# A change to a kernel

A Trainium2 kernel in raw Bass for eight cores. Each change is traced through the code before it is run; then its result is given, and at the end why.

## The inputs

From the reference program:

~~~python
kernel_name = 'mk_decoder_preln_d1_seqx_r8_0b6122'
~~~

The reference program's inputs, by name, type and shape, before any split over the cores:

~~~text
x: float32 [4, 256, 128]
ctx_1024: float32 [4, 1601, 128]
L0_attn_P_q: float32 [16, 128, 64]
L0_attn_P_k: float32 [16, 128, 64]
L0_attn_P_v: float32 [16, 128, 64]
L0_attn_P_o: float32 [16, 128, 64]
L0_xattn_Wq: float32 [128, 1024]
L0_xattn_bq: float32 [1024]
L0_xattn_Wk: float32 [128, 1024]
L0_xattn_bk: float32 [1024]
L0_xattn_Wv: float32 [128, 1024]
L0_xattn_bv: float32 [1024]
L0_xattn_Wo: float32 [1024, 128]
L0_xattn_bo: float32 [128]
L0_xattn_ln_gamma: float32 [128]
L0_xattn_ln_beta: float32 [128]
L0_ffn_w_gate: int32 [384, 128]
L0_ffn_w_up: int32 [384, 128]
L0_ffn_w_down: int32 [128, 384]
~~~

## The kernel

This version passes the check below. Parts that the changes do not touch are left out, as marked.

~~~python
from contextlib import ExitStack
import concourse.bass as bass
from concourse import mybir
ALU = mybir.AluOpType
ACT = mybir.ActivationFunctionType
AX = mybir.AxisListType
F32 = mybir.dt.float32
F32R = mybir.dt.float32r
BF16 = mybir.dt.bfloat16
I32 = mybir.dt.int32
EPS = 1e-5
MASKED = -1e30
CORES = 8
P = 128
def decoder_layer(nc, x, mask, ctx_t, ctx_k, pq, pk, pv, po, wq, bq_t, wk_t, bk_t, wv_t, bv_t, wo, bo, gamma, beta,
                  w_gate_t, w_up_t, w_down_t, out):
    SQ, D = x.shape
    SK = ctx_t.shape[1]
    HV = pv.shape[1]
    DK = 64
    H = HV // DK
    NP = H // 2
    KT = -(-SK // P)
    KL = SK - (KT - 1) * P
    FT = KT - 1
    SKP = SK + SK % 2
    BANK = 512
    CUTS = (0, BANK, 2 * BANK, 2 * BANK + (SK - 2 * BANK) // 4 * 2, SK)
    CH = len(CUTS) - 1
    HID = w_gate_t.shape[1]
    HT = HID // P
    TEMP = 1.0 / float(DK) ** 0.5
    SHARP = float(DK) ** 0.5
    GROUPS = H // 4
    with ExitStack() as ctx:
        def sb(name, shape, dt=F32):
            return ctx.enter_context(nc.sbuf_tensor(name, shape, dt))
        def pb(name, shape):
            return ctx.enter_context(nc.psum_tensor(name, shape, F32))
        def sem(name):
            return ctx.enter_context(nc.semaphore(name))
        w_pq, w_pk, w_pv = sb("w_pq", [P, HV]), sb("w_pk", [P, HV]), sb("w_pv", [P, HV])
        w_po = sb("w_po", [P, NP, D])
        w_wq = sb("w_wq", [P, HV])
        w_wk = sb("w_wk", [P, NP, D])
        w_wv = sb("w_wv", [P, NP, D])
        w_wo = sb("w_wo", [P, NP, D])
        bq_t8 = sb("bq_t8", [P, NP])
        bq_c, bk_c, bv_c = sb("bq_c", [P, NP]), sb("bk_c", [P, NP]), sb("bv_c", [P, NP])
        bo_row, gamma_all, beta_all = sb("bo_row", [P, D]), sb("gamma_all", [P, D]), sb("beta_all", [P, D])
        gate_int, up_int = sb("gate_int", [P, HID], I32), sb("up_int", [P, HID], I32)
        down_int = sb("down_int", [P, HT, D], I32)
        mask_in = sb("mask_in", [P, SQ])
        ctx_raw = sb("ctx_raw", [P, SKP])
        keys_raw = sb("keys_raw", [P, KT, D])
        ident = sb("ident", [P, P])
        ident_b = sb("ident_b", [P, P], BF16)
        mask_b = sb("mask_b", [P, 2, SQ], BF16)
        warm = sb("warm", [P, P], BF16)
        nhalf = sb("nhalf", [P, 2])
        bk_heads, bq_heads = sb("bk_heads", [P, NP, 2]), sb("bq_heads", [P, 2])
        wq_turned, w_qk, kq_bias = sb("wq_turned", [P, P]), sb("w_qk", [P, 2, P]), sb("kq_bias", [P, 2])
# ... lines 63 to 74 left out
        sq_sum, var3, rstd3 = sb("sq_sum", [P, 1]), sb("var3", [P, 1]), sb("rstd3", [P, 1])
        xt0, xt1, xt2 = sb("xt0", [P, SQ]), sb("xt1", [P, P]), sb("xt2", [P, P])
        stats, mv, var, rstd = sb("stats", [P, 2, 6]), sb("mv", [P, 2, 2]), sb("var", [P, 2]), sb("rstd", [P, 2])
        y, fin = sb("y", [P, D]), sb("fin", [P, D])
# ... lines 79 to 94 left out
        qf_raw = h_all[:, :, :, :].rearrange("p k c n -> p (k c) n")
        ks = w_vo[:, :, :].rearrange("p h d -> p (h d)").rearrange("p (c n) -> p c n", n=SQ)
        qk_prod = probs[:, 1, 0:HV].rearrange("p (c n) -> p c n", c=NP)
        o_self = probs[:, 0, 0:HV]
        o_self_t = probs[:, 1, 0:HV].rearrange("p (c n) -> p c n", c=NP)
        ps_s = pb("ps_s", [P, 4, 512])
        ps_t = [pb("ps_t0", [P, 512]), pb("ps_t1", [P, 512])]
        ps_zy = pb("ps_zy", [P, 2, 512])
        ps_z, ps_y = ps_zy[:, 0, :], ps_zy[:, 1, :]
        x_got, mask_got = sem("x_got"), sem("mask_got")
        pq_got, pk_got, pv_got, po_got = sem("pq_got"), sem("pk_got"), sem("pv_got"), sem("po_got")
        wq_got, wk_got, wv_got, wo_got = sem("wq_got"), sem("wk_got"), sem("wv_got"), sem("wo_got")
        ctx_got, keys_got = sem("ctx_got"), sem("keys_got")
        bias_got, rows_got, ffn_got = sem("bias_got"), sem("rows_got"), sem("ffn_got")
        ident_done, identb_done = sem("ident_done"), sem("identb_done")
        mask_done = sem("mask_done")
        ones_done, pad_done, bk_done, bv_done = sem("ones_done"), sem("pad_done"), sem("bk_done"), sem("bv_done")
        ks1_done, ctxhi_done, ctx_split, keyshi_done, keys_split = (sem(n) for n in ("ks1_done", "ctxhi_done", "ctx_split", "keyshi_done",
                                                                            "keys_split"))
        ffn_scaled, spare_done = sem("ffn_scaled"), sem("spare_done")
        dve_step, pool_step = sem("dve_step"), sem("pool_step")
        var_done, rstd_done = sem("var_done"), sem("rstd_done")
        xn0_done, xt0_mm, warm_done, xt0_dve = sem("xn0_done"), sem("xt0_mm"), sem("warm_done"), sem("xt0_dve")
        xn_done, xt_mm, xt_cp = sem("xn_done"), sem("xt_mm"), sem("xt_cp")
        qs_mm, ks_mm, qs_done, ks_done = sem("qs_mm"), sem("ks_mm"), sem("qs_done"), sem("ks_done")
        xt0_act, prod_done, diag_mm = sem("xt0_act"), sem("prod_done"), sem("diag_mm")
        gap_done, ediag_done = sem("gap_done"), sem("ediag_done")
        logit_mm, nmax_done, es_done = sem("logit_mm"), sem("nmax_done"), sem("es_done")
        vs_mm, os_done, ot_mm, ot_cp, ys_mm, x1_done = (sem(n) for n in ("vs_mm", "os_done", "ot_mm",
                                                                                  "ot_cp", "ys_mm", "x1_done"))
        wqt_mm, wqt_cp, wqk_mm, wqk_cp = sem("wqt_mm"), sem("wqt_cp"), sem("wqk_mm"), sem("wqk_cp")
        fold_mm, vo_cp, bo_mm, bo_done = sem("fold_mm"), sem("vo_cp"), sem("bo_mm"), sem("bo_done")
        qc_mm, qc_act, qc_dve = sem("qc_mm"), sem("qc_act"), sem("qc_dve")
        g1_done = sem("g1_done")
        t_mm, t_done = sem("t_mm"), sem("t_done")
        qf_mm, qfhi_done, qflo_done = sem("qf_mm"), sem("qfhi_done"), sem("qflo_done")
        s_mm, ebias_done, exp_done = sem("s_mm"), sem("ebias_done"), sem("exp_done")
        pt_mm, pthi_done, ptlo_done = sem("pt_mm"), sem("pthi_done"), sem("ptlo_done")
        av_mm, z_cp, zlast_cp, y_mm, y_added = (sem(n) for n in ("av_mm", "z_cp", "zlast_cp", "y_mm", "y_added"))
# ... lines 134 to 140 left out
        QF_PARTS = [(0, 0, 1), (1, 0, 1), (0, 1, 3), (1, 1, 3), (0, 4, 4), (1, 4, 4)]
        def qf_bank(part):
            return ps_t[part][:, :] if part < 2 else ps_zy[:, part % 2, :]
        def qf_part(part):
            a, p0, n = QF_PARTS[part]
            src = qf_bank(part)[:, 0:n * P].rearrange("p (c n) -> p c n", n=P)
            heads = slice(2 * p0 + a, 2 * (p0 + n - 1) + a + 1, 2)
            return src, qf_hi[:, heads, :], qf_lo[:, heads, :]
        def qf_parts_for(h):
            return max(i + 1 for i, (a, p0, n) in enumerate(QF_PARTS) if a == h % 2 and p0 <= h // 2 < p0 + n)
        def logit_bank(g):
            banks = (ps_zy[:, :, :], ps_s[:, 0:2, :], ps_s[:, 2:4, :], ps_zy[:, :, :])[g]
            return banks.rearrange("p a (j n) -> p a j n", j=2)
        def key_bank(n):
            return (ps_s[:, 2, :], ps_s[:, 3, :], ps_t[0][:, :], ps_t[1][:, :])[n]
        def turned(first, n=1):
            bank, col = ((ps_s[:, 0, :], first * P) if first < 4 else (ps_s[:, 1, :], (first - 4) * P) if first < 6
                         else (ps_s[:, 3, :], (first - 6) * P))
            return bank[:, col:col + n * P]
        def up_bank(c):
            return (ps_s[:, 3, :], ps_z, ps_y)[c]
        def vo_bank(n, a):
            return (ps_s[:, a, :], ps_zy[:, a, :])[n]
        def y_last(a):
            return (ps_z, ps_s[:, 2, :])[a][:, 0:P]
        def chunk_width(c):
            return CUTS[c + 1] - CUTS[c]
        WARM, LEAD_WARM = 42, 4
        DIAG = ps_t[0][:, 0:H]
        Y_SELF = ps_s[:, 2, 0:P]
        WQ_TURN = ps_s[:, 3, 3 * P:4 * P]
        FIRST_ORDER = (2, 0, 1, 3)
        TAIL_WARM = 13
        TG = -(-KT // 4)
        def group_tiles(g):
            return range(4 * g, min(4 * g + 4, KT))
        def tile_keys(i):
            return P if i < FT else KL
        def turned_group(u, g):
            j, a, n = u // 2, u % 2, tile_keys(4 * g)
            tiles = slice(group_tiles(g).start, group_tiles(g).stop)
            src = ps_t[g % 2][0:n, 0:len(group_tiles(g)) * P].rearrange("p (i q) -> p i q", q=P)
            return src, pt_hi[0:n, j % 2, tiles, a, :], pt_lo[0:n, j % 2, tiles, a, :]
        def chunks_for(g):
            return min(c + 1 for c in range(CH) if CUTS[c + 1] >= min((4 * g + 4) * P, SK))
        @block.sync
        def _(sp):
            def load(s, dst, src):
                sp.dma_start(dst, src).then_inc(s, 16)
            load(x_got, x_in[:, :, :], x.rearrange("(t p) d -> p t d", p=P))
            load(mask_got, mask_in[:, :], mask)
            load(pq_got, w_pq[:, :], pq)
            load(pk_got, w_pk[:, :], pk)
            load(ctx_got, ctx_raw[:, 0:SK], ctx_t)
            load(pv_got, w_pv[:, :], pv)
            load(bias_got, bq_c[:, :], bq_t)
            load(bias_got, bk_c[:, :], bk_t)
            load(bias_got, bv_c[:, :], bv_t)
            load(wq_got, w_wq[:, :], wq)
            load(po_got, w_po[:, :, :], po.rearrange("(c p) d -> p c d", p=P))
            load(wv_got, w_wv[:, :, :], wv_t)
            load(wo_got, w_wo[:, :, :], wo.rearrange("(c p) d -> p c d", p=P))
            load(wk_got, w_wk[:, :, :], wk_t)
            load(keys_got, keys_raw[:, 0:FT, :], ctx_k[0:FT * P].rearrange("(i p) d -> p i d", p=P))
            load(keys_got, keys_raw[0:KL, FT, :], ctx_k[FT * P:SK])
            load(rows_got, bo_row[:, :], bo.partition_broadcast(P))
            load(rows_got, gamma_all[:, :], gamma.partition_broadcast(P))
            load(rows_got, beta_all[:, :], beta.partition_broadcast(P))
            load(ffn_got, gate_int[:, :], w_gate_t)
            load(ffn_got, up_int[:, :], w_up_t)
            load(ffn_got, down_int[:, :, :], w_down_t.rearrange("(c p) d -> p c d", p=P))
            sp.wait_ge(fin_done, 1)
            sp.dma_start(out, fin[:, :]).then_inc(out_put, 16)
            sp.wait_ge(out_put, 16)
        @block.gpsimd
        def _(pool):
            steps = [0]
            def then(ins):
                steps[0] += 1
                ins.then_inc(pool_step, 1)
                pool.wait_ge(pool_step, steps[0])
            def inverse_root(k, t=0):
                pool.wait_ge(var_done, k + 1)
                pool.tensor_tensor(rstd[:, t:t + 1], var[:, t:t + 1], nhalf[:, 0:1], ALU.pow).then_inc(rstd_done, 1)
                pool.wait_ge(rstd_done, k + 1)
            then(pool.memset(nhalf[:, :], -0.5))
            then(pool.memset(ident[:, :], 0.0))
            pool.affine_select(out=ident[:, :], in_=ident[:, :], compare_op=ALU.not_equal, fill=1.0, base=0,
                               pattern=[[-1, P]], channel_multiplier=1).then_inc(ident_done, 1)
            pool.wait_ge(ident_done, 1)
            pool.tensor_copy(ident_b[:, :], ident[:, :]).then_inc(identb_done, 1)
            pool.wait_ge(identb_done, 1)
            then(pool.memset(head_ones[:, :], 0.0))
            then(pool.memset(head_ones[0:DK, 0:1], 1.0))
            pool.memset(head_ones[DK:P, 1:2], 1.0).then_inc(ones_done, 1)
            pool.wait_ge(ones_done, 1)
            then(pool.memset(bk_heads[:, :, :], 0.0))
            then(pool.memset(bq_heads[:, :], 0.0))
            pool.memset(ctx_raw[:, SK:SKP], 0.0).then_inc(pad_done, 1)
            pool.wait_ge(pad_done, 1)
            inverse_root(0)
            inverse_root(1, 1)
            def own_products(k):
                half = slice(k * NP // 2, (k + 1) * NP // 2)
                pool.wait_ge(qs_done, k + 1)
                pool.wait_ge(ks_done, 2 * k + 1)
                pool.wait_ge(ks1_done, 1)
                pool.tensor_tensor(qk_prod[:, half, :], qs[:, half, :], ks[:, half, 0:P], ALU.mult).then_inc(prod_done, 1)
                pool.wait_ge(prod_done, k + 1)
            def context_rest(k):
                cols = slice(CUTS[k], CUTS[k + 1] if k < CH - 1 else SKP)
                pool.tensor_tensor(ctx_lo[:, cols], ctx_raw[:, cols], ctx_hi[:, cols].bitcast(F32),
                                   ALU.subtract).then_inc(ctx_split, 1)
                pool.wait_ge(ctx_split, k + 1)
# ... lines 255 to 262 left out
            for a in range(2):
                rows = slice(a * DK, (a + 1) * DK)
                then(pool.tensor_copy(bq_heads[rows, a:a + 1], bq_c[rows, 0:1]))
            then(pool.tensor_copy(bk_heads[0:DK, :, 0], bk_c[0:DK, :]))
            then(pool.tensor_copy(bk_heads[DK:P, :, 1], bk_c[DK:P, :]))
            pool.tensor_scalar(bq_t8[:, :], bq_c[:, :], TEMP, None, ALU.mult).then_inc(bk_done, 1)
            pool.wait_ge(bk_done, 1)
            inverse_root(2)
            pool.wait_ge(xn_done, 1)
            pool.wait_ge(keys_got, 32)
            for k, (rows, tiles) in enumerate(((P, slice(0, FT)), (KL, slice(FT, KT)))):
                pool.tensor_copy(keys_hi[0:rows, tiles, :], keys_raw[0:rows, tiles, :]).then_inc(keyshi_done, 1)
                pool.wait_ge(keyshi_done, k + 1)
# ... lines 276 to 306 left out
        def _(pe):
            def fold_values(first, last):
                for p in range(first, last):
                    for a in range(2):
                        rows = slice(a * DK, (a + 1) * DK)
                        mm = pe.matmul(vo_bank(p // 4, a)[:, p % 4 * P:(p % 4 + 1) * P], w_wv[rows, p, :],
                                       w_wo[rows, p, :], start=True, stop=True)
                    mm.then_inc(fold_mm, 1)
            def value_bias(room):
                pe.wait_ge(bv_done, 1)
                pe.matmul(room, ones[:, :], bv_wo[:, 0, :], start=True, stop=True).then_inc(bo_mm, 1)
            def keep_warm(n, bank):
                for _k in range(n):
                    pe.matmul(bank, ident_b[:, :], mask_b[:, :, :].rearrange("p j n -> p (j n)"), start=True,
                              stop=True)
            def stay_warm(n, bank):
                for _k in range(n):
                    pe.matmul(bank[:, 0:P], warm[:, :], warm[:, :], start=True, stop=True)
            pe.wait_ge(warm_done, 1)
            stay_warm(WARM, ps_t[1])
            pe.wait_ge(ident_done, 1)
            def mask_logits(bank):
                pe.matmul(bank.rearrange("p j n -> p (j n)"), ident_b[:, :],
                          mask_b[:, :, :].rearrange("p j n -> p (j n)"), start=True, stop=False)
            def self_q(n):
                for p in range(4 * n, 4 * n + 4):
                    mm = pe.matmul(ps_t[n][:, (p % 4) * P:(p % 4 + 1) * P], w_pq[:, p * P:(p + 1) * P], xt0[:, 0:P],
                                   start=True, stop=True)
                mm.then_inc(qs_mm, 1)
            def self_k(n):
                for p in range(2 * n, 2 * n + 2):
                    dst, cols = key_bank(n)[:, (p % 2) * SQ:(p % 2 + 1) * SQ], slice(p * P, (p + 1) * P)
                    mm = pe.matmul(dst, w_pk[:, cols], xt0[:, :], start=True, stop=True)
                mm.then_inc(ks_mm, 1)
            def logits(g):
                banks = logit_bank(g)
                for j in range(2):
                    p = 2 * g + j
                    for a in range(2):
                        rows = slice(a * DK, (a + 1) * DK)
                        mm = pe.matmul(banks[:, a, j, :], qs[rows, p, :], ks[rows, p, :], start=False, stop=(j == 1))
                        if j == 1:
                            mm.then_inc(logit_mm, 1)
            def masks(g):
                for a in range(2):
                    mask_logits(logit_bank(g)[:, a])
            def diagonal(k):
                pe.wait_ge(ones_done, 1)
                pe.wait_ge(prod_done, k + 1)
                for p in range(k * NP // 2, (k + 1) * NP // 2):
                    mm = pe.matmul(DIAG[:, 2 * p:2 * p + 2], qk_prod[:, p, :], head_ones[:, :], start=True, stop=True)
                mm.then_inc(diag_mm, 1)
            def values(n):
                pe.wait_ge(pv_got, 16)
                pe.wait_ge(qs_done, n + 1)
                pe.matmul(ps_t[1 - n][:, :], xt0[:, 0:P], w_pv[:, n * BANK:(n + 1) * BANK], start=True,
                          stop=True).then_inc(vs_mm, 1)
            def turn_input(t):
                pe.wait_ge(xn0_done, t + 1)
                pe.transpose(ps_s[:, 3 - t, 0:P], xn0[:, t, :], ident[:, :]).then_inc(xt0_mm, 1)
            pe.wait_ge(identb_done, 1)
            pe.wait_ge(mask_done, 1)
            masks(0)
            turn_input(0)
            masks(1)
            turn_input(1)
            pe.wait_ge(pq_got, 16)
            pe.wait_ge(xt0_dve, 1)
            self_q(0)
            self_q(1)
            pe.wait_ge(pk_got, 16)
            pe.wait_ge(xt0_act, 1)
            self_k(0)
            self_k(1)
            pe.wait_ge(qs_done, 1)
            pe.wait_ge(ks_done, 1)
            logits(0)
            self_k(2)
            pe.wait_ge(ks1_done, 1)
            logits(1)
            pe.wait_ge(qs_done, 2)
            self_k(3)
            masks(2)
            pe.wait_ge(ks_done, 2)
            diagonal(0)
            logits(2)
            pe.wait_ge(es_done, 4)
            masks(3)
            pe.wait_ge(ks_done, 3)
            logits(3)
            values(0)
            pe.wait_ge(gap_done, 1)
            diagonal(1)
            def turn_self(c):
                return pe.transpose(turned(c), o_self[:, c * P:(c + 1) * P], ident[:, :])
            def project_self(c):
                return pe.matmul(Y_SELF, o_self_t[:, c, :], w_po[:, c, :], start=False, stop=(c == NP - 1))
            pe.wait_ge(es_done, 12)
            pe.wait_ge(wq_got, 16)
            pe.transpose(WQ_TURN, w_wq[:, 0:P], ident[:, :]).then_inc(wqt_mm, 1)
            pe.wait_ge(os_done, 1)
            for c in range(4):
                mm = turn_self(c)
            mm.then_inc(ot_mm, 1)
            pe.wait_ge(gap_done, 2)
            values(1)
            pe.matmul(Y_SELF, ident[:, :], x_in[:, 0, :], start=True, stop=False)
            pe.wait_ge(po_got, 16)
            pe.wait_ge(ot_cp, 1)
            project_self(0)
            project_self(1)
            pe.wait_ge(os_done, 2)
            turn_self(4)
            turn_self(5).then_inc(ot_mm, 1)
            project_self(2)
            pe.wait_ge(wqt_cp, 1)
            pe.wait_ge(os_done, 3)
            turn_self(6)
            turn_self(7).then_inc(ot_mm, 1)
            project_self(3)
            pe.wait_ge(ot_cp, 2)
            project_self(4)
            project_self(5)
            pe.wait_ge(ot_cp, 3)
            project_self(6)
            project_self(7).then_inc(ys_mm, 1)
            pe.wait_ge(es_done, H)
            pe.wait_ge(wqt_cp, 1)
            pe.wait_ge(wk_got, 16)
            pe.wait_ge(bk_done, 1)
            for a in range(2):
                rows = slice(a * DK, (a + 1) * DK)
                pe.matmul(ps_zy[:, a, 0:P], wq_turned[rows, :], w_wk[rows, 0, :], start=True, stop=True)
            pe.matmul(ps_y[:, P:P + 2], w_wk[:, 0, :], bq_heads[:, :], start=True, stop=True).then_inc(wqk_mm, 1)
# ... lines 441 to 444 left out
            fold_values(4, 6)
            def cross_q(first, last, bank):
                for p in range(first, last):
                    mm = pe.matmul(bank[:, (p - first) * P:(p - first + 1) * P], w_wq[:, p * P:(p + 1) * P], xt1[:, :],
                                   start=True, stop=True)
                mm.then_inc(qc_mm, 1)
            def fold_queries(part):
                _a, p0, n = QF_PARTS[part]
                for j in range(n):
                    for a in range(2):
                        rows = slice(a * DK, (a + 1) * DK)
                        mm = pe.matmul(qf_bank(part + a)[:, j * P:(j + 1) * P], w_wk[rows, p0 + j, :],
                                       q_c[rows, p0 + j, :], start=True, stop=True)
                        if j == n - 1:
                            mm.then_inc(qf_mm, 1)
            def bk_share(first, last, bank):
                for p in range(first, last):
                    mm = pe.matmul(bank[:, 2 * (p - first):2 * (p - first) + 2], q_c[:, p, :], bk_heads[:, p, :],
                                   start=True, stop=True)
                mm.then_inc(t_mm, 1)
# ... lines 465 to 479 left out
            def turn(u, g):
                pe.wait_ge(exp_done, CH * u + chunks_for(g))
                if TG * u + g >= 2:
                    pe.wait_ge(ptlo_done, TG * u + g - 1)
                for i in group_tiles(g):
                    n = tile_keys(i)
                    mm = pe.transpose(ps_t[g % 2][0:n, (i % 4) * P:(i % 4 + 1) * P], probs[:, u % 2, i * P:i * P + n],
                                      ident[:, :])
                mm.then_inc(pt_mm, 1)
            def context_sum(j, s, z, first, last):
                i, k = divmod(s, 3)
                n = tile_keys(i)
                c = keys_lo if k == 2 else keys_hi
                pt = pt_lo if k == 1 else pt_hi
                return pe.matmul(z, c[0:n, i, :], pt[0:n, j % 2, i, :, :].rearrange("p a n -> p (a n)"),
                                 start=first, stop=last)
            def weigh(j, first, last):
                if first == 0 < last:
                    pe.wait_ge(ptlo_done, TG * (2 * j + 2) - 1)
# ... lines 499 to 509 left out
            def project(j):
                pe.wait_ge(z_cp, j + 1)
                pe.wait_ge(vo_cp, 4)
                pe.wait_ge(y_added, j + 1)
                for a in range(2):
                    mm = pe.matmul(ps_y[:, a * P:(a + 1) * P], z_sb[:, j % 2, a, :], w_vo[:, 2 * j + a, :],
                                   start=True, stop=True)
                mm.then_inc(y_mm, 1)
            AV_STEPS = 3 * KT
            AV_CUTS = (0, 3, 6, 18, 18, 21, 25, AV_STEPS, AV_STEPS)
            pe.wait_ge(xn_done, 1)
            pe.transpose(ps_t[0][:, 0:P], xn1[:, :], ident[:, :]).then_inc(xt_mm, 1)
            fold_values(6, NP)
            pe.wait_ge(xt_cp, 1)
# ... lines 524 to 540 left out
            for u in range(H):
                j = u // 2 - 1
                def some(k):
                    if j >= 0:
                        weigh(j, AV_CUTS[4 * (u % 2) + k], AV_CUTS[4 * (u % 2) + k + 1])
# ... lines 546 to 569 left out
                else:
# ... lines 571 to 587 left out
                    for s in range(3 * FT, AV_STEPS):
                        mm = context_sum(last, s, z_last, False, s == AV_STEPS - 1)
                    mm.then_inc(av_mm, 1)
                    for a in range(2):
                        pe.wait_ge(zlast_cp, a + 1)
                        pe.matmul(y_last(a), z_sb[:, last % 2, a, :], w_vo[:, 2 * last + a, :], start=True,
                                  stop=True).then_inc(y_mm, 1)
                    keep_warm(TAIL_WARM, ps_s[:, 1, :])
            pe.wait_ge(x2c_done, 1)
            pe.transpose(ps_t[0][:, 0:P], x2c[:, :], ident[:, :]).then_inc(xt2_mm, 1)
            pe.wait_ge(ffn_scaled, 3)
            pe.wait_ge(xt2_cp, 1)
# ... lines 600 to 607 left out
            for c in range(HT):
                if c < HT - 1:
                    pe.wait_ge(ht_cp, c + 1)
                else:
                    pe.wait_ge(htlast_cp, 1)
                mm = pe.matmul(ps_t[1][:, 0:P], h_t[:, c, :], down_w[:, c, :], start=(c == 0), stop=(c == HT - 1))
            mm.then_inc(down_mm, 1)
        @block.scalar
        def _(act):
            def copy_vo(first, last, a):
                bank = vo_bank(first // 4, a)
                act.activation(w_vo[:, slice(2 * first + a, 2 * last + a - 1, 2), :],
                               bank[:, 0:(last - first) * P].rearrange("p (c n) -> p c n", n=P),
                               ACT.Copy).then_inc(vo_cp, 1)
            act.wait_ge(spare_done, 1)
            act.activation(spare[:, :], spare[:, :], ACT.Exp).then_inc(spare_done, 1)
            def keep_q(n):
                act.wait_ge(qs_mm, n + 1)
                act.activation(qs[:, 4 * n:4 * n + 4, :], ps_t[n][:, :].rearrange("p (c n) -> p c n", n=P),
                               ACT.Copy, scale=SHARP).then_inc(qs_done, 1)
            def exp_self(g, i):
                act.wait_ge(nmax_done, 2 * g + i // 2 + 1)
                logit = logit_bank(g)[:, i // 2, i % 2, :]
                act.activation(logit, logit, ACT.Exp, bias=nmx[:, 4 * g + i:4 * g + i + 1],
                               accum_out=sums_s[:, 4 * g + i:4 * g + i + 1]).then_inc(es_done, 1)
            def exp_diagonal(k):
                heads = slice(k * H // 2, (k + 1) * H // 2)
                act.wait_ge(gap_done, k + 1)
                act.activation(e_diag[:, heads], gap[:, heads], ACT.Exp).then_inc(ediag_done, 1)
            act.wait_ge(mask_got, 16)
            act.activation(mask_b[:, :, :], mask_in[:, :].unsqueeze(1).broadcast_to([P, 2, SQ]),
                           ACT.Copy).then_inc(mask_done, 1)
            act.wait_ge(xt0_mm, 2)
            act.activation(xt0[:, P:SQ], ps_s[:, 2, 0:P], ACT.Copy).then_inc(xt0_act, 1)
            keep_q(0)
            keep_q(1)
            act.wait_ge(ks_mm, 2)
            act.activation(ks[:, 2:4, :], key_bank(1).rearrange("p (c n) -> p c n", n=SQ), ACT.Copy).then_inc(ks1_done, 1)
            act.wait_ge(ctx_got, 16)
            act.wait_ge(pad_done, 1)
            act.activation(ctx_hi[:, :], ctx_raw[:, :], ACT.Copy).then_inc(ctxhi_done, 1)
            for g in range(GROUPS):
                for i in range(4):
                    exp_self(g, i)
                if g == 1:
                    exp_diagonal(0)
            exp_diagonal(1)
            act.wait_ge(wqk_mm, 1)
            act.activation(w_qk[:, :, :], ps_zy[:, :, 0:P], ACT.Copy, scale=TEMP)
            act.activation(kq_bias[:, :], ps_y[:, P:P + 2], ACT.Copy, scale=TEMP).then_inc(wqk_cp, 1)
            act.wait_ge(fold_mm, 4)
            copy_vo(0, 4, 0)
            copy_vo(0, 4, 1)
            def cross_bias(p, src):
                act.activation(q_c[:, p, :], src, ACT.Identity, bias=bq_t8[:, p:p + 1], scale=TEMP).then_inc(qc_act, 1)
            def round_queries(part):
                act.wait_ge(qf_mm, part + 1)
                src, hi, _lo = qf_part(part)
                if part < 2:
                    act.activation(hi, src, ACT.Identity, bias=kq_bias[:, part:part + 1]).then_inc(qfhi_done, 1)
                else:
                    act.activation(hi, src, ACT.Copy).then_inc(qfhi_done, 1)
            act.wait_ge(wqk_cp, 1)
            round_queries(0)
# ... lines 672 to 679 left out
            for p in range(1, 4):
                cross_bias(p, ps_t[1][:, (p - 1) * P:p * P])
            def keep_raw(part):
                act.wait_ge(qf_mm, part + 1)
                act.activation(qf_raw[:, 4 * (part - 4):4 * (part - 3), :], qf_part(part)[0], ACT.Copy).then_inc(qraw_done, 1)
            def exps(u, c):
                if c == 0:
                    act.wait_ge(ebias_done, u + 1)
                    if u >= 2:
                        act.wait_ge(pt_mm, TG * (u - 1))
                w = chunk_width(c)
                act.activation(probs[:, u % 2, CUTS[c]:CUTS[c + 1]], ps_s[:, c, 0:w], ACT.Exp,
                               bias=ebias[:, u:u + 1],
                               accum_out=sums[:, u, c:c + 1]).then_inc(exp_done, 1)
            def round_turned(u, g):
                j, a = u // 2, u % 2
                act.wait_ge(pt_mm, TG * u + g + 1)
                if g == 0 and a == 0 and j >= 2:
                    act.wait_ge(av_mm, j - 1)
                src, hi, _lo = turned_group(u, g)
                act.activation(hi, src, ACT.Copy).then_inc(pthi_done, 1)
            def copy_z(j):
                act.wait_ge(av_mm, j + 1)
                if j >= 2:
                    act.wait_ge(y_mm, j - 1)
                act.activation(z_sb[:, j % 2, :, :], ps_z[:, 0:2 * P].rearrange("p (a n) -> p a n", a=2),
                               ACT.Copy).then_inc(z_cp, 1)
            exps(0, 0)
            for u in range(H):
# ... lines 709 to 740 left out
            act.wait_ge(xt2_mm, 1)
            act.activation(xt2[:, :], ps_t[0][:, 0:P], ACT.Copy).then_inc(xt2_cp, 1)
            act.wait_ge(rstd3_done, 1)
            for c in range(HT):
                act.wait_ge(gate_mm, c + 1)
                act.activation(h_gate[:, c, :], ps_s[:, c, 0:P], ACT.Silu, scale=rstd3[:, 0:1]).then_inc(gate_done, 1)
            for c in range(HT - 1):
                act.wait_ge(ht_mm, c + 1)
                act.activation(h_t[:, c, :], ps_s[:, c, 0:P], ACT.Copy).then_inc(ht_cp, 1)
        @block.vector
        def _(dve):
            steps = [0]
            def mark(ins):
                steps[0] += 1
                ins.then_inc(dve_step, 1)
                return steps[0]
            def then(ins):
                dve.wait_ge(dve_step, mark(ins))
            def moments(tiles):
                told = [mark(dve.bn_stats(stats[:, t, :], src)) for t, src in enumerate(tiles)]
                for t in range(len(tiles)):
                    dve.wait_ge(dve_step, told[t])
                    told[t] = mark(dve.bn_aggr(mv[:, t, :], stats[:, t, :]))
                n = len(tiles)
                dve.wait_ge(dve_step, told[-1])
                dve.tensor_scalar(var[:, 0:n], mv[:, 0:n, 1], EPS, None, ALU.add).then_inc(var_done, 1)
            def normalise(k, tiles, dsts, done):
                moments(tiles)
                dve.wait_ge(rstd_done, k + 1)
                for t, (src, dst) in enumerate(zip(tiles, dsts)):
                    dve.tensor_scalar(dst, src, mv[:, t, 0:1], rstd[:, t:t + 1], ALU.subtract,
                                      ALU.mult).then_inc(done, 1)
            dve.memset(warm[:, :], 1.0).then_inc(warm_done, 1)
            dve.memset(spare[:, :], 0.0).then_inc(spare_done, 1)
            dve.wait_ge(x_got, 16)
# ... lines 776 to 790 left out
            def keep_k(n):
                dve.wait_ge(ks_mm, n + 1)
                dve.tensor_copy(ks[:, 2 * n:2 * n + 2, :],
                                key_bank(n).rearrange("p (c n) -> p c n", n=SQ)).then_inc(ks_done, 1)
            def maxima_self(g, a):
                dve.wait_ge(logit_mm, 2 * g + a + 1)
                cols = slice(4 * g + 2 * a, 4 * g + 2 * a + 2)
                dve.tensor_reduce(nmx[:, cols], logit_bank(g)[:, a], AX.X, ALU.max, negate=True).then_inc(nmax_done, 1)
            def diagonal_gap(k):
                heads = slice(k * H // 2, (k + 1) * H // 2)
                dve.wait_ge(diag_mm, k + 1)
                dve.wait_ge(nmax_done, GROUPS * (k + 1))
                dve.tensor_tensor(gap[:, heads].rearrange("p (g a j) -> p g a j", a=2, j=2),
                                  DIAG[:, heads].rearrange("p (g j a) -> p g a j", a=2, j=2),
                                  nmx[:, heads].rearrange("p (g a j) -> p g a j", a=2, j=2),
                                  ALU.add).then_inc(gap_done, 1)
            def inverse_sums(heads):
                dve.wait_ge(es_done, heads.stop)
                return mark(dve.reciprocal(rsum_s[:, heads], sums_s[:, heads]))
            def weights(heads, inverted):
                dve.wait_ge(ediag_done, heads.start // 8 + 1)
                dve.wait_ge(dve_step, inverted)
                return mark(dve.tensor_tensor(w_diag[:, heads], e_diag[:, heads], rsum_s[:, heads], ALU.mult))
            def weigh_values(heads):
                n, first = heads.stop - heads.start, heads.start % 8 * DK
                dve.wait_ge(vs_mm, heads.start // 8 + 1)
                dve.tensor_tensor(o_self[:, heads.start * DK:heads.stop * DK].rearrange("p (h k) -> p h k", k=DK),
                                  ps_t[1 - heads.start // 8][:, first:first + n * DK].rearrange("p (h k) -> p h k", k=DK),
                                  w_diag[:, heads].unsqueeze(2).broadcast_to([P, n, DK]), ALU.mult).then_inc(os_done, 1)
            def copy_turned(n, first, last):
                dve.wait_ge(ot_mm, n)
                dve.tensor_copy(o_self_t[:, first:last, :],
                                turned(first, last - first).rearrange("p (c n) -> p c n", n=P)).then_inc(ot_cp, 1)
            keep_k(0)
            maxima_self(0, 0)
            maxima_self(0, 1)
            keep_k(2)
            maxima_self(1, 0)
            maxima_self(1, 1)
            keep_k(3)
            diagonal_gap(0)
            maxima_self(2, 0)
            maxima_self(2, 1)
            maxima_self(3, 0)
            inverted = inverse_sums(slice(0, 8))
            maxima_self(3, 1)
            dve.wait_ge(dve_step, weights(slice(0, 8), inverted))
            weigh_values(slice(0, 8))
            diagonal_gap(1)
            dve.wait_ge(wqt_mm, 1)
            dve.tensor_copy(wq_turned[:, :], WQ_TURN).then_inc(wqt_cp, 1)
            copy_turned(1, 0, 4)
            inverted = inverse_sums(slice(8, H))
            dve.wait_ge(dve_step, weights(slice(8, H), inverted))
            weigh_values(slice(8, 12))
            weigh_values(slice(12, H))
            copy_turned(2, 4, 6)
            copy_turned(3, 6, NP)
            dve.wait_ge(ys_mm, 1)
            normalise(2, [Y_SELF], [xn1[:, :]], xn_done)
            dve.tensor_copy(x1[:, :], Y_SELF).then_inc(x1_done, 1)
            rest_summed = []
            def centre_rest():
                dve.wait_ge(dve_step, rest_summed[0])
                then(dve.bn_stats(xb_stats[:, :], xb[:, :]))
                then(dve.bn_aggr(xb_mv[:, :], xb_stats[:, :]))
                dve.tensor_scalar(nm_xb[:, :], xb_mv[:, 0:1], -1.0, None, ALU.mult)
                dve.tensor_scalar(xb[:, :], xb[:, :], xb_mv[:, 0:1], None, ALU.subtract)
            def start_sums():
                dve.wait_ge(bo_mm, 1)
                dve.wait_ge(rows_got, 48)
                dve.tensor_tensor(bo_all[:, :], ps_y[:, 0:P], bo_row[:, :], ALU.add).then_inc(bo_done, 1)
                dve.wait_ge(xn_done, 1)
                dve.wait_ge(x1_done, 1)
                rest_summed.append(mark(dve.tensor_tensor(xb[:, :], x1[:, :], beta_all[:, :], ALU.add)))
                dve.wait_ge(bo_done, 1)
                dve.tensor_tensor(y[:, :], bo_all[:, :], xn1[:, :], ALU.add).then_inc(y_added, 1)
            dve.wait_ge(xt_mm, 1)
            dve.tensor_copy(xt1[:, :], ps_t[0][:, 0:P]).then_inc(xt_cp, 1)
            def query_rest(part):
                src, hi, lo = qf_part(part)
                dve.wait_ge(qfhi_done, part + 1)
                if part < 2:
                    dve.scalar_tensor_tensor(out=lo, in0=src, scalar=kq_bias[:, part:part + 1], in1=hi.bitcast(F32),
                                             op0=ALU.add, op1=ALU.subtract).then_inc(qflo_done, 1)
                else:
                    dve.tensor_tensor(lo, src, hi.bitcast(F32), ALU.subtract).then_inc(qflo_done, 1)
            def copy_share(k, first, last, bank):
                dve.wait_ge(t_mm, k + 1)
                heads = slice(2 * first, 2 * last)
                share = bank[:, 0:2 * (last - first)]
                dve.tensor_copy(t_bk[:, heads], share).then_inc(t_done, 1)
            def maximum(u, c):
                dve.wait_ge(s_mm, CH * u + (FIRST_ORDER.index(c) if u == 0 else c) + 1)
                return dve.tensor_reduce(mx[:, u, c:c + 1], ps_s[:, c, 0:chunk_width(c)], AX.X, ALU.max, negate=True)
            def exp_bias(u):
                maximum(u, CH - 2 if u > 0 else FIRST_ORDER[CH - 2])
                then(maximum(u, CH - 1))
                then(dve.tensor_reduce(nb[:, u:u + 1], mx[:, u, :], AX.X, ALU.min))
                if u == 0:
                    dve.wait_ge(t_done, 1)
                if u == 2:
                    dve.wait_ge(t_done, 2)
                dve.tensor_scalar(ebias[:, u:u + 1], nb[:, u:u + 1], t_bk[:, u:u + 1], t_bk[:, u:u + 1], ALU.subtract,
                                  ALU.add).then_inc(ebias_done, 1)
            def rest_turned(u, g):
                j, a = u // 2, u % 2
                dve.wait_ge(pthi_done, TG * u + g + 1)
                if g == 0 and a == 0 and j >= 2:
                    dve.wait_ge(av_mm, j - 1)
                src, hi, lo = turned_group(u, g)
                dve.tensor_tensor(lo, src, hi.bitcast(F32), ALU.subtract).then_inc(ptlo_done, 1)
            def sum_weights(j):
                dve.wait_ge(exp_done, CH * (2 * j + 2))
                heads = slice(2 * j, 2 * j + 2)
                return dve.tensor_reduce(sum1[:, heads], sums[:, heads, :], AX.X, ALU.add)
            def inverse_weights(j):
                heads = slice(2 * j, 2 * j + 2)
                return dve.reciprocal(rsum[:, heads], sum1[:, heads])
            def add_head(j, a):
                dve.wait_ge(y_mm, j + 1 if j < NP - 1 else j + 1 + a)
                return dve.scalar_tensor_tensor(out=y[:, :],
                                                in0=ps_y[:, a * P:(a + 1) * P] if j < NP - 1 else y_last(a),
                                                scalar=rsum[:, 2 * j + a:2 * j + a + 1], in1=y[:, :],
                                                op0=ALU.mult, op1=ALU.add)
# ... lines 916 to 1000 left out
            dve.wait_ge(down_mm, 1)
            dve.tensor_tensor(fin[:, :], ps_t[1][:, 0:P], x2[:, :], ALU.add).then_inc(fin_done, 1)
def kernel(**inputs):
    import numpy as np
# ... lines 1005 to 1008 left out
    def side_by_side(w):
        return w.transpose(1, 0, 2).reshape(w.shape[1], -1)
    def pairs(w):
        return w.reshape(w.shape[0], -1, P).transpose(2, 1, 0)
# ... lines 1013 to 1038 left out
        causal = np.where(np.tril(np.ones((rows, rows), bool)), 0.0, MASKED)
# ... lines 1040 to 1049 left out
    args = [nc.dram_tensor(f"in_{n}", per_core[0][n].shape, mybir.dt.from_np(per_core[0][n].dtype),
                           kind="ExternalInput").ap() for n in names]
    out = nc.dram_tensor("out_x", [rows, x.shape[2]], F32, kind="ExternalOutput").ap()
# ... lines 1053 to 1058 left out
~~~

## The check

Each version is built for the chip and then run in the instruction-level simulator with its race detector on. The run must end, and the outputs must be finite and agree with the reference within bounds. A version can fail by a data race, a semaphore race, a deadlock, NaN or inf, wrong values, a read of memory that it has not written, or a refusal by the build. The simulator fills memory that was never written with NaN and refuses most reads of bytes that still belong to an earlier tile.

## Change 1, to the kernel above

~~~diff
--- before.py
+++ after.py
@@ -50,7 +50,7 @@
         bo_row, gamma_all, beta_all = sb("bo_row", [P, D]), sb("gamma_all", [P, D]), sb("beta_all", [P, D])
         gate_int, up_int = sb("gate_int", [P, HID], I32), sb("up_int", [P, HID], I32)
         down_int = sb("down_int", [P, HT, D], I32)
-        mask_in = sb("mask_in", [P, SQ])
+        mask_in, causal = sb("mask_in", [P, 16]), sb("causal", [P, P])
         ctx_raw = sb("ctx_raw", [P, SKP])
         keys_raw = sb("keys_raw", [P, KT, D])
         ident = sb("ident", [P, P])
@@ -102,12 +102,13 @@
         ps_zy = pb("ps_zy", [P, 2, 512])
         ps_z, ps_y = ps_zy[:, 0, :], ps_zy[:, 1, :]
         x_got, mask_got = sem("x_got"), sem("mask_got")
+        pq2_got, pk2_got = sem("pq2_got"), sem("pk2_got")
         pq_got, pk_got, pv_got, po_got = sem("pq_got"), sem("pk_got"), sem("pv_got"), sem("po_got")
         wq_got, wk_got, wv_got, wo_got = sem("wq_got"), sem("wk_got"), sem("wv_got"), sem("wo_got")
         ctx_got, keys_got = sem("ctx_got"), sem("keys_got")
         bias_got, rows_got, ffn_got = sem("bias_got"), sem("rows_got"), sem("ffn_got")
         ident_done, identb_done = sem("ident_done"), sem("identb_done")
-        mask_done = sem("mask_done")
+        mask_done, causal_done = sem("mask_done"), sem("causal_done")
         ones_done, pad_done, bk_done, bv_done = sem("ones_done"), sem("pad_done"), sem("bk_done"), sem("bv_done")
         ks1_done, ctxhi_done, ctx_split, keyshi_done, keys_split = (sem(n) for n in ("ks1_done", "ctxhi_done", "ctx_split", "keyshi_done",
                                                                             "keys_split"))
@@ -120,8 +121,8 @@
         xt0_act, prod_done, diag_mm = sem("xt0_act"), sem("prod_done"), sem("diag_mm")
         gap_done, ediag_done = sem("gap_done"), sem("ediag_done")
         logit_mm, nmax_done, es_done = sem("logit_mm"), sem("nmax_done"), sem("es_done")
-        vs_mm, os_done, ot_mm, ot_cp, ys_mm, x1_done = (sem(n) for n in ("vs_mm", "os_done", "ot_mm",
-                                                                                  "ot_cp", "ys_mm", "x1_done"))
+        vs_mm, os_done, ot_mm, ot_cp, otlast_cp, ys_mm, x1_done = (sem(n) for n in ("vs_mm", "os_done", "ot_mm",
+                                                                                  "ot_cp", "otlast_cp", "ys_mm", "x1_done"))
         wqt_mm, wqt_cp, wqk_mm, wqk_cp = sem("wqt_mm"), sem("wqt_cp"), sem("wqk_mm"), sem("wqk_cp")
         fold_mm, vo_cp, bo_mm, bo_done = sem("fold_mm"), sem("vo_cp"), sem("bo_mm"), sem("bo_done")
         qc_mm, qc_act, qc_dve = sem("qc_mm"), sem("qc_act"), sem("qc_dve")
@@ -165,7 +166,7 @@
             return (ps_z, ps_s[:, 2, :])[a][:, 0:P]
         def chunk_width(c):
             return CUTS[c + 1] - CUTS[c]
-        WARM, LEAD_WARM = 42, 4
+        WARM, LEAD_WARM = 26, 7
         DIAG = ps_t[0][:, 0:H]
         Y_SELF = ps_s[:, 2, 0:P]
         WQ_TURN = ps_s[:, 3, 3 * P:4 * P]
@@ -188,9 +189,9 @@
             def load(s, dst, src):
                 sp.dma_start(dst, src).then_inc(s, 16)
             load(x_got, x_in[:, :, :], x.rearrange("(t p) d -> p t d", p=P))
-            load(mask_got, mask_in[:, :], mask)
-            load(pq_got, w_pq[:, :], pq)
-            load(pk_got, w_pk[:, :], pk)
+            for pq_half, pk_half, half in ((pq_got, pk_got, slice(0, BANK)), (pq2_got, pk2_got, slice(BANK, HV))):
+                load(pq_half, w_pq[:, half], pq[:, half])
+                load(pk_half, w_pk[:, half], pk[:, half])
             load(ctx_got, ctx_raw[:, 0:SK], ctx_t)
             load(pv_got, w_pv[:, :], pv)
             load(bias_got, bq_c[:, :], bq_t)
@@ -230,6 +231,13 @@
             pool.wait_ge(ident_done, 1)
             pool.tensor_copy(ident_b[:, :], ident[:, :]).then_inc(identb_done, 1)
             pool.wait_ge(identb_done, 1)
+            then(pool.memset(causal[:, :], 0.0))
+            then(pool.affine_select(out=causal[:, :], in_=causal[:, :], compare_op=ALU.is_ge, fill=MASKED, base=0,
+                                    pattern=[[-1, P]], channel_multiplier=1))
+            pool.tensor_copy(mask_b[:, :, 0:P], causal[:, :].unsqueeze(1).broadcast_to([P, 2, P])).then_inc(causal_done, 1)
+            pool.wait_ge(causal_done, 1)
+            inverse_root(0)
+            inverse_root(1, 1)
             then(pool.memset(head_ones[:, :], 0.0))
             then(pool.memset(head_ones[0:DK, 0:1], 1.0))
             pool.memset(head_ones[DK:P, 1:2], 1.0).then_inc(ones_done, 1)
@@ -238,8 +246,6 @@
             then(pool.memset(bq_heads[:, :], 0.0))
             pool.memset(ctx_raw[:, SK:SKP], 0.0).then_inc(pad_done, 1)
             pool.wait_ge(pad_done, 1)
-            inverse_root(0)
-            inverse_root(1, 1)
             def own_products(k):
                 half = slice(k * NP // 2, (k + 1) * NP // 2)
                 pool.wait_ge(qs_done, k + 1)
@@ -365,22 +371,26 @@
                 pe.wait_ge(xn0_done, t + 1)
                 pe.transpose(ps_s[:, 3 - t, 0:P], xn0[:, t, :], ident[:, :]).then_inc(xt0_mm, 1)
             pe.wait_ge(identb_done, 1)
+            pe.wait_ge(causal_done, 1)
             pe.wait_ge(mask_done, 1)
             masks(0)
+            masks(1)
+            stay_warm(LEAD_WARM, ps_t[1])
             turn_input(0)
-            masks(1)
             turn_input(1)
             pe.wait_ge(pq_got, 16)
             pe.wait_ge(xt0_dve, 1)
             self_q(0)
-            self_q(1)
             pe.wait_ge(pk_got, 16)
             pe.wait_ge(xt0_act, 1)
             self_k(0)
             self_k(1)
+            pe.wait_ge(pq2_got, 16)
+            self_q(1)
             pe.wait_ge(qs_done, 1)
             pe.wait_ge(ks_done, 1)
             logits(0)
+            pe.wait_ge(pk2_got, 16)
             self_k(2)
             pe.wait_ge(ks1_done, 1)
             logits(1)
@@ -388,12 +398,12 @@
             self_k(3)
             masks(2)
             pe.wait_ge(ks_done, 2)
-            diagonal(0)
             logits(2)
             pe.wait_ge(es_done, 4)
             masks(3)
             pe.wait_ge(ks_done, 3)
             logits(3)
+            diagonal(0)
             values(0)
             pe.wait_ge(gap_done, 1)
             diagonal(1)
@@ -427,7 +437,7 @@
             pe.wait_ge(ot_cp, 2)
             project_self(4)
             project_self(5)
-            pe.wait_ge(ot_cp, 3)
+            pe.wait_ge(otlast_cp, 1)
             project_self(6)
             project_self(7).then_inc(ys_mm, 1)
             pe.wait_ge(es_done, H)
@@ -619,6 +629,7 @@
                 act.activation(w_vo[:, slice(2 * first + a, 2 * last + a - 1, 2), :],
                                bank[:, 0:(last - first) * P].rearrange("p (c n) -> p c n", n=P),
                                ACT.Copy).then_inc(vo_cp, 1)
+            act.dma_start(mask_in[:, :], mask[:, SQ - 16:SQ]).then_inc(mask_got, 16)
             act.wait_ge(spare_done, 1)
             act.activation(spare[:, :], spare[:, :], ACT.Exp).then_inc(spare_done, 1)
             def keep_q(n):
@@ -634,24 +645,29 @@
                 heads = slice(k * H // 2, (k + 1) * H // 2)
                 act.wait_ge(gap_done, k + 1)
                 act.activation(e_diag[:, heads], gap[:, heads], ACT.Exp).then_inc(ediag_done, 1)
+            act.wait_ge(warm_done, 1)
             act.wait_ge(mask_got, 16)
-            act.activation(mask_b[:, :, :], mask_in[:, :].unsqueeze(1).broadcast_to([P, 2, SQ]),
-                           ACT.Copy).then_inc(mask_done, 1)
+            act.activation(mask_b[:, :, P:SQ], warm[:, :].unsqueeze(1).broadcast_to([P, 2, P]), ACT.Copy,
+                           scale=mask_in[:, 0:1]).then_inc(mask_done, 1)
             act.wait_ge(xt0_mm, 2)
             act.activation(xt0[:, P:SQ], ps_s[:, 2, 0:P], ACT.Copy).then_inc(xt0_act, 1)
             keep_q(0)
-            keep_q(1)
             act.wait_ge(ks_mm, 2)
             act.activation(ks[:, 2:4, :], key_bank(1).rearrange("p (c n) -> p c n", n=SQ), ACT.Copy).then_inc(ks1_done, 1)
+            keep_q(1)
             act.wait_ge(ctx_got, 16)
             act.wait_ge(pad_done, 1)
             act.activation(ctx_hi[:, :], ctx_raw[:, :], ACT.Copy).then_inc(ctxhi_done, 1)
             for g in range(GROUPS):
                 for i in range(4):
                     exp_self(g, i)
-                if g == 1:
+                if g == 2:
                     exp_diagonal(0)
             exp_diagonal(1)
+            for n, (first, last) in enumerate(((0, 4), (4, 6))):
+                act.wait_ge(ot_mm, n + 1)
+                act.activation(o_self_t[:, first:last, :], turned(first, last - first).rearrange("p (c n) -> p c n", n=P),
+                               ACT.Copy).then_inc(ot_cp, 1)
             act.wait_ge(wqk_mm, 1)
             act.activation(w_qk[:, :, :], ps_zy[:, :, 0:P], ACT.Copy, scale=TEMP)
             act.activation(kq_bias[:, :], ps_y[:, P:P + 2], ACT.Copy, scale=TEMP).then_inc(wqk_cp, 1)
@@ -817,10 +833,6 @@
                 dve.tensor_tensor(o_self[:, heads.start * DK:heads.stop * DK].rearrange("p (h k) -> p h k", k=DK),
                                   ps_t[1 - heads.start // 8][:, first:first + n * DK].rearrange("p (h k) -> p h k", k=DK),
                                   w_diag[:, heads].unsqueeze(2).broadcast_to([P, n, DK]), ALU.mult).then_inc(os_done, 1)
-            def copy_turned(n, first, last):
-                dve.wait_ge(ot_mm, n)
-                dve.tensor_copy(o_self_t[:, first:last, :],
-                                turned(first, last - first).rearrange("p (c n) -> p c n", n=P)).then_inc(ot_cp, 1)
             keep_k(0)
             maxima_self(0, 0)
             maxima_self(0, 1)
@@ -828,10 +840,10 @@
             maxima_self(1, 0)
             maxima_self(1, 1)
             keep_k(3)
-            diagonal_gap(0)
             maxima_self(2, 0)
             maxima_self(2, 1)
             maxima_self(3, 0)
+            diagonal_gap(0)
             inverted = inverse_sums(slice(0, 8))
             maxima_self(3, 1)
             dve.wait_ge(dve_step, weights(slice(0, 8), inverted))
@@ -839,13 +851,12 @@
             diagonal_gap(1)
             dve.wait_ge(wqt_mm, 1)
             dve.tensor_copy(wq_turned[:, :], WQ_TURN).then_inc(wqt_cp, 1)
-            copy_turned(1, 0, 4)
             inverted = inverse_sums(slice(8, H))
             dve.wait_ge(dve_step, weights(slice(8, H), inverted))
             weigh_values(slice(8, 12))
             weigh_values(slice(12, H))
-            copy_turned(2, 4, 6)
-            copy_turned(3, 6, NP)
+            dve.wait_ge(ot_mm, 3)
+            dve.tensor_copy(o_self_t[:, 6:NP, :], turned(6, 2).rearrange("p (c n) -> p c n", n=P)).then_inc(otlast_cp, 1)
             dve.wait_ge(ys_mm, 1)
             normalise(2, [Y_SELF], [xn1[:, :]], xn_done)
             dve.tensor_copy(x1[:, :], Y_SELF).then_inc(x1_done, 1)
~~~

### Trace

1. The diff, in order.
- `mask_in` becomes [P, 16]; `causal` [P, P] is new. SBUF change per partition: −960 + 512 = −448 bytes.
- New semaphores: `pq2_got`, `pk2_got`, `causal_done`, `otlast_cp`.
- `WARM` 42 to 26, `LEAD_WARM` 4 to 7.
- SP loads pq and pk in halves 0:512 and 512:HV; its mask load goes.
- Pool builds `causal`, copies it to `mask_b[:, :, 0:P]`, and runs both inverse roots before `head_ones`.
- PE: wait on `causal_done`; `masks(1)` and a `stay_warm` on `ps_t[1]` before `turn_input`; `self_q(1)` after `self_k(1)`; `diagonal(0)` after `logits(3)`; `otlast_cp` replaces `ot_cp, 3`.
- ACT: mask DMA, second half of `mask_b` from `warm`, `keep_q(1)` later, `exp_diagonal(0)` after g == 2, two copies into `o_self_t`.
- DVE: `diagonal_gap(0)` later, `copy_turned` gone, one last copy left.

2. Mask values. For `causal`, the select keeps the input where p − j ≥ 0 and fills MASKED elsewhere. The host's `np.tril` keeps column ≤ row. `ident` uses the same form with `not_equal` and gets ones at p = j, so the fill semantics agree. The memset is in `then`, so the select reads finished zeros; the select is in `then` too, so the copy reads finished data, even across Q7 cores.

3. Is the other half of the mask constant? SQ is 256 (two 128-row tiles, four `ks_mm` banks with two 256-wide blocks each). The kernel's own rows are tile 0, since queries use `xt0[:, 0:P]`. Tile 1 is either wholly before or wholly after it if a sequence has two tiles, giving 0 or MASKED throughout. The host lines that assemble the mask are left out, so this rests on the printed `causal` of rows × rows and the two-tile shape. The result is 1.0 × `mask_in[:, 0:1]`, rounded to bf16 as before.

4. Operands of that ACTIVATE. `warm` is bf16 [P, P], broadcast to [P, 2, P]; the output is [P, 2, 128]. The scale is an fp32 [P, 1] SBUF pointer, which the Trainium skill (ScalarE: Activation LUTs) allows. ACT waits on `warm_done` 1 and `mask_got` 16; the only increment of `mask_got` is now the ACT DMA. The source is [128, 16] and so is the destination. The skill lists ACT as an HWDGE issuer. PE waits for `causal_done` and `mask_done` before `masks(0)`; both halves are written.

5. Weight halves. `self_q(0)` reads columns 0:512, `self_q(1)` 512:1024. `self_k(0)` and `(1)` read 0:512; `self_k(2)` 512:768; `self_k(3)` 768:1024. `pq_got` precedes `self_q(0)`, `pk_got` precedes `self_k(0)`, `pq2_got` precedes `self_q(1)`, `pk2_got` precedes `self_k(2)`. Each semaphore gets 16 from one DMA, so no mixing.

6. PSUM at the start. `masks(0)` uses `ps_zy`, `masks(1)` banks 0 and 1 of `ps_s`, the warm matmuls `ps_t[1]`, which nobody reads yet. `turn_input` writes `ps_s` banks 3 and 2. `self_k(0)` overwrites bank 2 after `xt0_act` 1, `self_k(1)` overwrites bank 3 after `xt0_dve` 1. `self_q(1)` overwrites `ps_t[1]`, after the warm matmuls on the same engine.

7. Does `self_k(2)` in `ps_t[0]` meet `keep_q(0)`? `qs_done` 1 stands before `logits(0)`, which comes first. `self_k(3)` in `ps_t[1]` follows `qs_done` 2. `logits(1)` needs pairs 2 and 3: `ks1_done` and `qs_done` 1. `masks(2)` on banks 2, 3 follows `ks_done` 1 and `ks1_done`. ACT waits `ks_mm` 2 before `keep_q(1)`; PE issues both `self_k` calls without needing `keep_q(1)`. No cycle.

8. Pool's early inverse roots wait `var_done` 1 and 2, produced by DVE from x. `nhalf` is written before. `ones_done` and `pad_done` come later, and their printed waiters are downstream of `xt0`. The DVE lines that normalise x are left out; the printed lines show no need there for a pad or ones signal.

9. Moved diagonal. Trip on DVE: `maxima_self(3, 0)` waits `logit_mm` 7, from `logits(3)`, which needs `es_done` 4 and `ks_done` 3; both precede. `diagonal_gap(0)` waits `diag_mm` 1 and `nmax_done` 4, already 7. PE's `diagonal(0)` needs `prod_done` 1 from Pool (`qs_done` 1, `ks_done` 1, `ks1_done` 1). ACT runs groups 0 to 2, then waits `gap_done` 1: DVE reaches it without group 3's exps. Then `inverse_sums` needs `es_done` 8, and `weights` needs `ediag_done` 1; neither closes a loop.
`DIAG` lies in `ps_t[0]`; `self_k(2)`'s result there was read by `ks_done` 2. `diagonal(1)` writes the bank after `gap_done` 1, `values(1)` after `gap_done` 2. `values(0)` uses `ps_t[1]`, read out by `ks_done` 3.

10. ACT copies into `o_self_t`, the same bytes as `qk_prod`. Could ACT overwrite products PE still reads? The old DVE copies came after `diag_mm` 2. ACT passes `exp_diagonal(1)` first, which waits `gap_done` 2; DVE raised that after its own wait on `diag_mm` 2. That closes it, for all eight products. The DVE copy of columns 6:8 follows its own `diag_mm` 2 wait.

11. Counts. `ot_mm` 1 after tiles 0–3 (bank 0), 2 after 4–5 (bank 1), 3 after 6–7 (bank 3). ACT reads bank 0 at 1 and bank 1 at 2; DVE reads bank 3 at 3. PE waits `ot_cp` 1 before tile 0, `ot_cp` 2 before tile 4, `otlast_cp` 1 before tile 6. Meanwhile PE writes bank 2 and `ps_t[0]`, never the bank being copied: bank 1's transposes begin while ACT reads bank 0. Tiles 6–7 in bank 3 follow `wqt_cp` 1.

12. Cycle around those copies? ACT waits `ot_mm` 2, so PE needs `os_done` 2, so DVE needs `vs_mm` 2 and `ediag_done` 2. PE issues `values(1)` after `gap_done` 2, before its `ot_cp` 1 wait, and ACT has already passed `exp_diagonal(1)`. `es_done` 16 is also behind ACT. No loop.

13. Waits removed from DVE: `ot_mm` 1 and 2. Next, `weigh_values(8:12)` writes `o_self` columns 512 up, while PE turns 0:512; disjoint. `normalise(2)` still waits `ys_mm`. Later writers of `ps_s` banks 0 and 1 on PE sit behind `ot_cp` 2. ACT's `exps` on `probs` sit behind `ebias_done`, after `ys_mm`.

14. `LEAD_WARM` may be used in unprinted lines too; a longer run of warming matmuls changes no value. Semaphores total roughly a hundred, under the 256 on the core, of which some are reserved.

15. Weighing: no fault found. The riskiest new access is ACT's write to `o_self_t` over `qk_prod`, closed by `act.wait_ge(gap_done, k + 1)` with k = 1. Remaining doubt is the left-out host mask and DVE lines. The forecast is a pass.

Verdict before the run: it passes the check (chance of passing: 88 in 100).

### Result

The version passed the check.

## Why change 1 passed

A near version failed with a semaphore race:

~~~text
SemaphoreRace: PE (I-233) waits for semaphore $102 pq_got >= 16, which can be met by SP (I-48) (incremented it to 16) and also by SP (I-50) (incremented it to 32): on hardware the wait may pass after either.
~~~

From that version to this one (the hunks that bear on the fault; 16 others are left out):

~~~diff
--- before.py
+++ after.py
@@ -103,4 +103,5 @@
         ps_z, ps_y = ps_zy[:, 0, :], ps_zy[:, 1, :]
         x_got, mask_got = sem("x_got"), sem("mask_got")
+        pq2_got, pk2_got = sem("pq2_got"), sem("pk2_got")
         pq_got, pk_got, pv_got, po_got = sem("pq_got"), sem("pk_got"), sem("pv_got"), sem("po_got")
         wq_got, wk_got, wv_got, wo_got = sem("wq_got"), sem("wk_got"), sem("wv_got"), sem("wo_got")
@@ -189,8 +190,7 @@
                 sp.dma_start(dst, src).then_inc(s, 16)
             load(x_got, x_in[:, :, :], x.rearrange("(t p) d -> p t d", p=P))
-            load(mask_got, mask_in[:, :], mask)
-            for half in (slice(0, BANK), slice(BANK, 2 * BANK)):
-                load(pq_got, w_pq[:, half], pq[:, half])
-                load(pk_got, w_pk[:, half], pk[:, half])
+            for pq_half, pk_half, half in ((pq_got, pk_got, slice(0, BANK)), (pq2_got, pk2_got, slice(BANK, HV))):
+                load(pq_half, w_pq[:, half], pq[:, half])
+                load(pk_half, w_pk[:, half], pk[:, half])
             load(ctx_got, ctx_raw[:, 0:SK], ctx_t)
             load(pv_got, w_pv[:, :], pv)
@@ -379,10 +386,10 @@
             self_k(0)
             self_k(1)
-            pe.wait_ge(pq_got, 32)
+            pe.wait_ge(pq2_got, 16)
             self_q(1)
             pe.wait_ge(qs_done, 1)
             pe.wait_ge(ks_done, 1)
             logits(0)
-            pe.wait_ge(pk_got, 32)
+            pe.wait_ge(pk2_got, 16)
             self_k(2)
             pe.wait_ge(ks1_done, 1)
~~~

The easiest place to break is the split weight load. `self_q(0)` may start once columns 0:512 of `w_pq` have landed, while the second half is still in flight. The near version sent both halves to `pq_got`: `load(pq_got, w_pq[:, half], pq[:, half])`. PE waited for 16 and later for 32. The message names I-233 waiting for `pq_got >= 16`, which SP I-48 or SP I-50 can meet.

The rule is in the message. The Trainium skill's DMA page gives the mechanism: each DMA adds 16 as separate engine increments and completion is not FIFO. With two DMAs in flight on one semaphore, 16 can therefore be a mixture.

This version pairs each half with its own semaphore: `(pq_got, pk_got, slice(0, BANK)), (pq2_got, pk2_got, slice(BANK, HV))`. `pe.wait_ge(pq2_got, 16)` stands before `self_q(1)`, and `pe.wait_ge(pk2_got, 16)` before `self_k(2)`. Each of the four receives exactly one DMA, so 16 means that half has landed. `pk_got` had the same shape in the near version, but the message does not name it.

The ACT copies over `qk_prod` hold too: `exp_diagonal(1)` waits for `gap_done` 2, which follows `diag_mm` 2.

The trace in hindsight. The forecast was right. Step 5 decided it: "Each semaphore gets 16 from one DMA, so no mixing" is exactly what the near version lacked. Steps 9 to 12 closed the moved diagonal and the new ACT copies.

One clause of step 11 is false: "bank 1's transposes begin while ACT reads bank 0". PE waits for `ot_cp` 1 before `project_self(0)`, and `turn_self(4)` comes later in PE's order, so ACT has finished reading bank 0 before the first transpose into bank 1. The slip is harmless, because the real order is stricter than the one the step describes.

Step 3 rested on left-out host lines for the claim that the second mask half is 0 or MASKED throughout. Step 8 rested on left-out DVE lines. The pass settles both doubts for the test's inputs in the simulator; a chip run is not run.

To carry over. When one load is split so that compute can start on the first part, check that parts whose DMAs are in flight together have separate semaphores: a wait for 16 on a semaphore shared by two DMAs in flight does not say which part landed.
